# A change to a kernel

A Trainium2 kernel in raw Bass. Each change is traced through the code before it is run; then its result is given, and at the end why.

## The inputs

From the reference program:

~~~python
kernel_name = 'mk_metaformer_d4_conv_nchw512_r4_a529e8'
~~~

The reference program's inputs, by name, type and shape:

~~~text
x: float32 [4, 128, 16, 16]
L0_conv_w_top: float32 [16, 128, 1, 1]
L0_conv_b_top: float32 [16]
L0_conv_w_center: float32 [16, 128, 1, 1]
L0_conv_b_center: float32 [16]
L0_conv_w_bottom: float32 [128, 128, 3, 3]
L0_conv_b_bottom: float32 [128]
L0_conv_w_out: float32 [128, 128, 3, 3]
L0_conv_b_out: float32 [128]
L0_ffn_gate_w: float32 [1, 128, 8]
L0_ffn_experts: float32 [8, 128, 128]
L1_conv_K_w: float32 [49, 128]
L1_conv_K_b: float32 [49]
L1_conv_conv0_w: float32 [128, 128]
L1_conv_conv0_b: float32 [128]
L1_conv_ln_w: float32 [128, 7, 7]
L1_conv_ln_b: float32 [128, 7, 7]
L1_conv_conv1_w: float32 [128, 128]
L1_conv_conv1_b: float32 [128]
L1_ffn_Wg: float32 [128, 8]
L1_ffn_W1: float32 [8, 128, 512]
L1_ffn_W2: float32 [8, 512, 128]
L2_conv_w_offset: float32 [3, 1, 3]
L2_conv_w_deform: float32 [1, 1, 3]
L2_conv_b_deform: float32 [1]
L2_ffn_Wg: float32 [128, 8]
L2_ffn_W1: float32 [8, 128, 512]
L2_ffn_b1: float32 [8, 512]
L2_ffn_W2: float32 [8, 512, 128]
L2_ffn_b2: float32 [8, 128]
L3_conv_conv_w: float32 [128, 1, 1, 1]
L3_conv_scale: float32 [1]
L3_conv_wf: float32 [1]
L3_ffn_w1: float32 [8, 128, 256]
L3_ffn_b1: float32 [8, 256]
L3_ffn_w2: float32 [8, 256, 128]
L3_ffn_b2: float32 [8, 128]
L3_ffn_wg: float32 [128, 8]
L3_ffn_bg: float32 [8]
~~~

## The kernel

This version passes the check below. Parts that the changes do not touch are left out, as marked.

~~~python
from contextlib import ExitStack
import numpy as np
import concourse.bass as bass
from concourse import mybir
F32 = mybir.dt.float32
F32R = mybir.dt.float32r
BF16 = mybir.dt.bfloat16
ALU = mybir.AluOpType
ACT = mybir.ActivationFunctionType
AX = mybir.AxisListType
C = 128
B = 4
SIDE = 16
PIX = SIDE * SIDE
N = B * PIX
HALF = N // 2
TT = N // C
PAD = SIDE + 2
PAB = 16
E = 8
TOPK0 = N // B // E
KW = 7
KK = KW * KW
POOL_T = 5
TH = 0.01
SALIENCY_AREA = 56 * 56
BIG = 3.0e38
GRID = SIDE + KW // 2
FREQ = (GRID * GRID - 1) // 2
QF = -(-(1 + 3 * FREQ) // C)
PARAM = {}
# ... lines 32 to 38 left out
    PARAM[_name] = (sum(c for _, c in PARAM.values()), _cols)
PARAM_COLS = sum(c for _, c in PARAM.values())
CONST = {}
for _name, _cols in [("center", C), ("mean", C), ("eps6", 1), ("eps5", 1), ("ident", C), ("ones", C),
                     ("minus_i", 1), ("shift", 3 * C), ("base", 3 * C)]:
    CONST[_name] = (sum(c for _, c in CONST.values()), _cols)
NORM_CONSTS = CONST["ident"][0]
CONST_COLS = sum(c for _, c in CONST.values())
UNITS = 2 * E
MOE = [
    dict(layer=1, ln=3, q=4, act="Silu", router="Wg1", b1=None, b2=None),
    dict(layer=2, ln=5, q=4, act="Gelu", router="Wg2", b1="L2_b1", b2="L2_b2"),
    dict(layer=3, ln=7, q=2, act="Relu", router="wg3", b1="L3_b1", b2="L3_b2"),
]
START_CLOCK = 7
LAST_COLUMNS = (slice(0, HALF // 2), slice(HALF // 2, HALF))
LN_EPS = ["eps6", "eps5"] * 4
SIGNALS = [
    "x0_loaded", "x1_loaded", "params_loaded", "norm_consts_loaded", "consts_loaded", "wb_loaded", "wo_loaded", "we_loaded", "dft_loaded", "rows_stored", "scores0_in", "scores1_in",
    "moe1_loaded", "moe2_loaded", "moe3_loaded", "stored",
    "borders_zero", "quiet_zero", "wb_split", "wo_split", "we_split", "pool_step",
    "centered", "squared", "variance", "log_var", "rstd", "normed", "norm_hi", "norm_lo",
    "dve_step",
    "proj_done", "top_ready", "center_ready", "scores_done", "score_max", "max_turned", "max_diag", "max_spread",
    "neg_max", "exp_done", "exp_summed", "exp_recip",
    "bottom_done", "bottom_biased", "bottom_turned", "bottom_ready", "mixed", "mix_added", "mix_hi", "mix_lo",
    "out_conv_done", "x1_ready",
    "gates_done", "expert_out", "expert_kept", "sink_in", "sink_sum", "plan_turned", "plan_ready",
    "gate_ready", "gated", "gated_sum", "pool_gated", "pool_sum",
    "picked", "picked_turned", "combined", "combined_turned", "x2_ready",
    "keys_done", "key_max", "key_exp", "key_diag", "key_turned", "key_ready", "img_turned", "img_ready_act", "img_ready_dve",
    "filt_done", "filt_in", "filt0_done", "stat_in", "stat_sum", "filt_rstd_ln", "filt_rstd", "filt_act", "filt1_done", "filt1_ready",
    "img_freq", "img_freq_kept", "filt_freq", "freq_mult", "img_back", "x3_ready",
    "pooled_in", "offset_done", "pos_ready", "dist_done", "hat_ready", "deform_done", "deform_exp", "x5_ready",
    "alpha_in", "one_added", "sal_done", "sal_rectified", "sal_ready", "sal_sig", "x7_ready",
    "logits_done", "exp_in", "exp_out", "routed", "route_turned", "rows_ready",
    "w1_split", "w2_high", "w2_split", "hidden_sums", "hidden", "hidden_hi_act", "hidden_hi_dve", "hidden_lo", "part_sums", "scaled",
    "state_added", "last_sums", "last_scaled", "last_added",
]
def metaformer(nc, dram, out):
    ctx = ExitStack()
    with ctx:
        def sb(name, shape, dt=F32, scope=ctx):
            return scope.enter_context(nc.sbuf_tensor(name, shape, dt))
        s = {name: ctx.enter_context(nc.semaphore(name)) for name in SIGNALS}
        x = sb("x", [C, N])
        xn = sb("xn", [C, N])
        xh = sb("xh", [C, N], F32R)
        xl = sb("xl", [C, N], F32R)
        sq = sb("sq", [C, N])
        rstd = sb("rstd", [C, N])
        par = sb("par", [C, PARAM_COLS])
        cst = sb("cst", [C, CONST_COLS])
        quiet = sb("quiet", [C, 512], BF16)
        wa = sb("wa", [C, E, 1024])
        wb = sb("wb", [C, E, 1024])
        dft_x = sb("dft_x", [C, 2, QF * C])
        dft_k = sb("dft_k", [KK, QF * C])
        dft_o = sb("dft_o", [C, QF, PIX])
        shiftw = sb("shiftw", [C, 3, C])
        small = sb("small", [C, 1024])
        ps = ctx.enter_context(nc.psum_tensor("ps", [C, 8, 512], F32))
        with ExitStack() as scope:
            xp = sb("xp", [C, B, PAD, PAD], scope=scope)
            xph = sb("xph", [C, B, PAD, PAD], F32R, scope)
            xpl = sb("xpl", [C, B, PAD, PAD], F32R, scope)
            yp = sb("yp", [C, B, PAD, PAD], scope=scope)
            w33 = sb("w33", [C, 2, 9 * C], scope=scope)
            w33h = sb("w33h", [C, 2, 9 * C], F32R, scope)
            w33l = sb("w33l", [C, 2, 9 * C], F32R, scope)
            expo = sb("expo", [C, B, 2, PIX], scope=scope)
            bot = sb("bot", [C, N], scope=scope)
            bot_t = sb("bot_t", [C, TT, C], scope=scope)
            top = sb("top", [PAB, N], scope=scope)
            cen = sb("cen", [PAB, N], scope=scope)
            we = sb("we", [C, E * C], scope=scope)
            weh = sb("weh", [C, E * C], F32R, scope)
            wel = sb("wel", [C, E * C], F32R, scope)
        picked = bot[0:E, :]
        with ExitStack() as scope:
            img_t = sb("img_t", [C, TT, C], scope=scope)
            key_d = sb("key_d", [KK, B, KK], scope=scope)
            keye = sb("keye", [KK, N], scope=scope)
            key_t = sb("key_t", [C, TT, KK], scope=scope)
            filt = sb("filt", [C, 4, B, KK], scope=scope)
            filt_t = sb("filt_t", [KK, B * C], scope=scope)
            img_f = sb("img_f", [C, QF, B * C], scope=scope)
            prod_f = sb("prod_f", [C, QF, B * C], scope=scope)
        pos = img_f[:, 0:3, :].rearrange("p a (b c) -> p (a b) c", b=4)
        hat = prod_f[:, 0:3, :].rearrange("p a (b c) -> p (a b) c", b=4)
        spread = img_t[:, 0:4, :]
        fm = sq
        with ExitStack() as scope:
            hid = sb("hid", [C, 2, 4, 512], scope=scope)
            hidh = sb("hidh", [C, 2, 4, 512], F32R, scope)
            hidl = sb("hidl", [C, 2, 4, 512], F32R, scope)
            rows = sb("rows", [E, N], scope=scope)
            scores_all = sb("scores_all", [C, 2, N], scope=scope)
            wst_h = sb("wst_h", [C, 2, 1024], F32R, scope)
            wst_l = sb("wst_l", [C, 2, 1024], F32R, scope)
        parts = rstd
        at = [0]
        def piece(cols, rows=C):
            at[0] += cols
            assert at[0] <= 1024
            return small[0:rows, at[0] - cols:at[0]]
        mx, mx4, mxd, nmx, es, rs = piece(4), piece(1, B), piece(4, B), piece(4), piece(4), piece(4)
        plan, r8, r8b, top8 = piece(64), piece(8), piece(8), piece(8, E)
        pick_w, cnt = piece(64), piece(8)
        kmx, kbias, kes, krs = [piece(4, KK) for _ in range(4)]
        st = piece(4)
        pool4, wpool, gate4 = piece(4), piece(12), piece(4)
        lg, lg2, ew, oh1, oh2, wgt, rem, tops, pair, m8 = [piece(64) for _ in range(9)] + [piece(8)]
        neg_wf, neg_b = piece(1), piece(1)
        gate, share = oh1, oh2
        def p(name, rows=C):
            at0, cols = PARAM[name]
            return par[0:rows, at0:at0 + cols]
        def k(name, rows=C):
            at0, cols = CONST[name]
            return cst[0:rows, at0:at0 + cols]
        ident = k("ident")
        def half(t, h):
            return t[:, h * HALF:(h + 1) * HALF]
        def bank(n, rows=C, cols=512, first=0):
            return ps[0:rows, n, first:first + cols]
        def f32(t):
            return t.bitcast(F32)
        def tiles(t):
            return t.rearrange("p (t e) -> p t e", e=E)
        def over(t, n):
            return t.unsqueeze(2).to_broadcast([t.shape[0], t.shape[1], n])
        def again(t, n):
            return t.unsqueeze(1).to_broadcast([t.shape[0], n, t.shape[1]])
        def inside(t, b):
            return t[:, b, 1:1 + SIDE, 1:1 + SIDE]
        def x_ready(eng, version, h):
            if version == 0:
                eng.wait_ge(s[f"x{h}_loaded"], 16)
            elif version in (4, 6, 8):
                eng.wait_ge(s["state_added"], UNITS * (version // 2 - 1) - 1 + h)
            else:
                eng.wait_ge(s[f"x{version}_ready"], h + 1)
        def wait_count(eng, name, value):
            if not isinstance(value, int) or value > 0:
                eng.wait_ge(s[name], value)
        CHUNKS = [sum(MOE[j]["q"] for j in range(m)) * UNITS for m in range(3)]
        block = ctx.enter_context(nc.Block())
        @block.sync
        def _(sp):
            def load_scores(m, e, q):
                sp.dma_start(scores_all[:, q, :], dram["rows"][m, e:e + 1, :].to_broadcast([C, N])).then_inc(s[f"scores{q}_in"], 16)
            def spread_scores(m):
                sp.wait_ge(s["rows_ready"], 2 * m + 2)
                sp.dma_start(dram["rows"][m], rows[:]).then_inc(s["rows_stored"], 16)
                sp.wait_ge(s["rows_stored"], 16 * (m + 1))
                for q in range(2):
                    wait_count(sp, "scaled", UNITS * m + 2 * (q - 1))
                    load_scores(m, q, q)
                for i in range(E // 2 - 1):
                    for q in range(2):
                        sp.wait_ge(s["scaled"], i * 4 + (UNITS * m + 2 * (q + 1)))
                        load_scores(m, i * 2 + (q + 2), q)
            sp.dma_start(cst[:, 0:NORM_CONSTS], dram["consts"][:, 0:NORM_CONSTS]).then_inc(s["norm_consts_loaded"], 16)
# ... lines 203 to 216 left out
            spread_scores(0)
            sp.wait_ge(s["w2_split"], E)
            sp.dma_start(wa[:, :, 0:512], dram["moe3"]).then_inc(s["moe3_loaded"], 16)
            spread_scores(1)
# ... lines 221 to 227 left out
        def _(pool):
# ... lines 229 to 231 left out
            def split(hi, lo, src, done, n):
                pool.tensor_copy(hi, src).then_inc(s["pool_step"], 1)
                pool.wait_ge(s["pool_step"], n)
                pool.tensor_tensor(lo, src, f32(hi), ALU.subtract).then_inc(done, 1)
# ... lines 236 to 253 left out
            for m, spec in enumerate(MOE):
                src = wb if spec["layer"] == 2 else wa
                unit0 = UNITS * m
                if m == 0:
                    x_ready(pool, 2, 1)
                pool.wait_ge(s[f"moe{spec['layer']}_loaded"], 16)
                def split_half(e, q, first, done):
                    at0, at1 = first * spec["q"] * C, (first + 1) * spec["q"] * C
                    pool.tensor_copy(wst_h[:, q, at0:at1], src[:, e, at0:at1])
                    pool.drain()
                    pool.tensor_tensor(wst_l[:, q, at0:at1], src[:, e, at0:at1], f32(wst_h[:, q, at0:at1]),
                                       ALU.subtract).then_inc(s[done], 1)
                def split_first(e, q):
                    wait_count(pool, "hidden_sums", e * (2 * spec["q"]) + (CHUNKS[m] - 2 * spec["q"]))
                    split_half(e, q, 0, "w1_split")
                def split_second(e, q, high_by_act=False):
                    if high_by_act:
                        at0, at1 = spec["q"] * C, 2 * spec["q"] * C
                        pool.tensor_tensor(wst_l[:, q, at0:at1], src[:, e, at0:at1], f32(wst_h[:, q, at0:at1]),
                                           ALU.subtract).then_inc(s["w2_split"], 1)
                        return
                    wait_count(pool, "part_sums", e * 2 + (unit0 - 2))
                    split_half(e, q, 1, "w2_split")
                def add_parts(e, halves=(0, 1), high_by_act=False):
                    for h in halves:
                        if high_by_act and h == 1:
                            pool.wait_ge(s["w2_high"], e + 1)
                        pool.wait_ge(s["scaled"], e * 2 + (unit0 + h + 1))
                        pool.tensor_tensor(half(x, h), half(x, h), half(parts, h), ALU.add).then_inc(s["state_added"], 1)
                for q in range(2):
# ... lines 284 to 292 left out
        def _(pe):
            def mm3(o, wh, wl, xhi, xlo, start=True, stop=True):
                pe.matmul(o, wh, xhi, start=start, stop=False)
                pe.matmul(o, wl, xhi, start=False, stop=False)
                return pe.matmul(o, wh, xlo, start=False, stop=stop)
            def center(n, h):
                x_ready(pe, n, h)
                pe.matmul(bank(h), k("center"), half(x, h), start=True, stop=True).then_inc(s["centered"], 1)
            def variance(n, h):
                pe.wait_ge(s["squared"], 2 * n + h + 1)
                pe.matmul(bank(2 + h), k("mean"), half(sq, h), start=True, stop=True).then_inc(s["variance"], 1)
            def norm(n, halves=(0, 1)):
                for h in halves:
                    center(n, h)
                for h in halves:
                    variance(n, h)
            def keep_clock(n, b):
                for _ in range(n):
                    pe.matmul(bank(b), quiet[:, 0:C], quiet[:], start=True, stop=True)
# ... lines 312 to 334 left out
            def scores(b):
                pe.wait_ge(s["top_ready"], b // 2 + 1)
                pe.wait_ge(s["center_ready"], b // 2 + 1)
                if b == 0:
                    pe.wait_ge(s["top_ready"], 2)
                    pe.wait_ge(s["center_ready"], 2)
                for j in range(2):
                    last = pe.matmul(bank(b, cols=PIX, first=j * PIX), top[:, b * PIX + j * C:b * PIX + (j + 1) * C],
                                     cen[:, b * PIX:(b + 1) * PIX], start=True, stop=True)
                last.then_inc(s["scores_done"], 1)
            def turn_max():
                pe.wait_ge(s["consts_loaded"], 16)
                pe.wait_ge(s["score_max"], B)
                pe.transpose(bank(6, B, C), mx, ident).then_inc(s["max_turned"], 1)
            def spread_max():
                pe.wait_ge(s["max_diag"], 1)
                pe.matmul(bank(6, cols=B, first=256), k("ones", B), mxd, start=True, stop=True).then_inc(s["max_spread"], 1)
# ... lines 352 to 370 left out
            def gates(h):
                pe.wait_ge(s["normed"], 3 + h)
                if h == 0:
                    pe.wait_ge(s["x1_ready"], 1)
                for t in range(4 * h, 4 * h + 4):
                    last = pe.matmul(bank(4, cols=E, first=t * E), xn[:, t * C:(t + 1) * C], p("gate_w"), start=True, stop=True)
                return last
# ... lines 378 to 388 left out
            def expert_rows(n):
                t, g = divmod(n, 2)
                if n >= 4:
                    pe.wait_ge(s["expert_kept"], n - 3)
                o = bank(ring[n % 4])
                cols, ecols = slice(t * C, (t + 1) * C), slice(g * 512, (g + 1) * 512)
                pe.matmul(o, xh[:, cols], weh[:, ecols], start=True, stop=False)
                pe.matmul(o, xh[:, cols], wel[:, ecols], start=False, stop=False)
                pe.matmul(o, xl[:, cols], weh[:, ecols], start=False, stop=True).then_inc(s["expert_out"], 1)
# ... lines 398 to 433 left out
            def img_pieces(*numbers):
                for n in numbers:
                    q, j = divmod(n, 2)
                    if n == 8:
                        pe.wait_ge(s["img_freq_kept"], 1)
                    ins = pe.matmul(bank(q % 4), dft_x[:, j, q * C:(q + 1) * C],
                                    img_t.rearrange("p (b j) c -> p j b c", j=2)[:, j], start=(j == 0), stop=(j == 1))
                    if j == 1:
                        ins.then_inc(s["img_freq"], 1)
# ... lines 443 to 472 left out
            img_pieces(8, 9)
            pe.wait_ge(s["filt1_ready"], 1)
            fring = [5, 6, 7]
            def filt_freq(q):
                if q >= 3:
                    pe.wait_ge(s["freq_mult"], q - 2)
                pe.matmul(bank(fring[q % 3]), dft_k[:, q * C:(q + 1) * C], filt_t[:], start=True, stop=True).then_inc(s["filt_freq"], 1)
            filt_freq(0)
            filt_freq(1)
            pe.wait_ge(s["img_freq_kept"], QF)
            for q in range(QF):
                if q + 2 < QF:
                    filt_freq(q + 2)
                pe.wait_ge(s["freq_mult"], q + 1)
                for b in range(B):
                    last = pe.matmul(bank(b, cols=PIX), prod_f[:, q, b * C:(b + 1) * C], dft_o[:, q, :],
                                     start=(q == 0), stop=(q == QF - 1))
                    if q == QF - 1 and b % 2:
                        last.then_inc(s["img_back"], 1)
            def mixture(m):
                spec = MOE[m]
                q_n, n = spec["q"], spec["ln"]
                sets = 4 // q_n
                norm(n)
                keep_clock(5, 7)
                for h in range(2):
                    pe.wait_ge(s["normed"], 2 * n + h + 1)
                    for t in range(4 * h, 4 * h + 4):
                        last = pe.matmul(bank(4, cols=E, first=t * E), xn[:, t * C:(t + 1) * C], p(spec["router"]),
                                         start=True, stop=True)
                last.then_inc(s["logits_done"], 1)
                def front(e, h, q, peeled=False):
                    if h == 0:
                        pe.wait_ge(s["w1_split"], e + (E * m + 1))
                    for f in range(q_n):
                        if not peeled and (sets == 1 or not isinstance(e, int) or e > 0):
                            wait_count(pe, "hidden", e * (2 * q_n) + (CHUNKS[m] + q_n * (h - sets) + f + 1))
                        mm3(bank(h % sets * q_n + f), wst_h[:, q, f * C:(f + 1) * C], wst_l[:, q, f * C:(f + 1) * C],
                            half(xh, h), half(xl, h)).then_inc(s["hidden_sums"], 1)
                def back(e, h, q, columns=(slice(0, HALF),)):
                    wait_count(pe, "scaled", e * 2 + (UNITS * m + h - (3 if m else 1)))
                    if h == 0:
                        pe.wait_ge(s["w2_split"], e + (E * m + 1))
                    for cols in columns:
                        o = bank(6 - 2 * q + h)
                        if cols is not columns[-1]:
                            pe.wait_ge(s["scaled"], UNITS * (m + 1) - 3)
                            o = bank(6)
                        for f in range(q_n):
                            pe.wait_ge(s["hidden_lo"], e * (2 * q_n) + (CHUNKS[m] + q_n * h + f + 1))
                            first = (q_n + f) * C
                            last = mm3(o[:, cols], wst_h[:, q, first:first + C], wst_l[:, q, first:first + C],
                                       hidh[:, h, f, cols], hidl[:, h, f, cols], start=(f == 0), stop=(f == q_n - 1))
                        last.then_inc(s["part_sums" if cols is columns[-1] else "last_sums"], 1)
                def expert(e, q):
                    front(e, 1, q)
                    back(e, 0, q)
                    front(e + 1, 0, 1 - q)
                    back(e, 1, q)
                pe.wait_ge(s["norm_hi"], 4 + 2 * m + 1)
                pe.wait_ge(s["norm_lo"], 4 + 2 * m + 1)
                front(0, 0, 0, peeled=True)
                pe.wait_ge(s["norm_hi"], 4 + 2 * m + 2)
                pe.wait_ge(s["norm_lo"], 4 + 2 * m + 2)
                front(0, 1, 0)
                pe.wait_ge(s["routed"], m + 1)
                for t in range(TT):
                    last = pe.transpose(bank(4 + t // 4, E, C, t % 4 * C), wgt[:, t * E:(t + 1) * E], ident)
                    if t % 4 == 3:
                        last.then_inc(s["route_turned"], 1)
                back(0, 0, 0)
                front(1, 0, 1)
                pe.wait_ge(s["rows_ready"], 2 * m + 2)
                back(0, 1, 0)
                for i in range(E // 2 - 1):
                    for q in range(2):
                        expert(i * 2 + (1 + q), 1 - q)
                front(E - 1, 1, 1)
                back(E - 1, 0, 1)
                back(E - 1, 1, 1, LAST_COLUMNS)
            mixture(0)
            norm(4)
            keep_clock(10, 7)
            for b in range(B):
                if b % 2 == 0:
                    pe.wait_ge(s["pooled_in"], b // 2 + 1)
                    if b:
                        pe.wait_ge(s["normed"], 10)
                pe.matmul(bank(b if b in (0, 3) else 7 - b, cols=3 * C), spread[:, b, :], shiftw.rearrange("p k i -> p (k i)"),
                          start=True, stop=True).then_inc(s["offset_done"], 1)
            for b in range(B):
                keep_clock(3, 7)
                pe.wait_ge(s["hat_ready"], b + 1)
                for j in range(3):
                    last = pe.matmul(bank(2 - b // 2, cols=1, first=b), hat[:, 3 * b + j, :], wpool[:, 3 * b + j:3 * b + j + 1],
                                     start=(j == 0), stop=(j == 2))
                if b % 2:
                    last.then_inc(s["deform_done"], 1)
            keep_clock(3, 7)
            mixture(1)
            norm(6)
            keep_clock(10, 7)
            for b in range(B):
                if b == 2:
                    keep_clock(1, 7)
                if b % 2 == 0:
                    pe.wait_ge(s["alpha_in"], b // 2 + 1)
# ... lines 580 to 586 left out
        def _(act):
            def norm(n, split=None):
                if n == 0:
                    act.wait_ge(s["norm_consts_loaded"], 16)
                if n in (0, 4, 6):
                    act.preload_act_table_set("natural_log_exp_and_others")
                def square(h):
                    act.wait_ge(s["centered"], 2 * n + h + 1)
                    act.activation(half(sq, h), bank(h), ACT.Square).then_inc(s["squared"], 1)
                def inverse_root(h):
                    act.wait_ge(s["variance"], 2 * n + h + 1)
                    act.activation(half(rstd, h), bank(2 + h), ACT.Ln, bias=k(LN_EPS[n])).then_inc(s["log_var"], 1)
                    act.wait_ge(s["log_var"], 2 * n + h + 1)
                    act.activation(half(rstd, h), half(rstd, h), ACT.Exp, scale=-0.5).then_inc(s["rstd"], 1)
                def high_part(h):
                    if split is not None:
                        act.wait_ge(s["normed"], 2 * n + h + 1)
                        act.activation(half(xh, h), half(xn, h), ACT.Copy).then_inc(s["norm_hi"], 1)
                if n == 1:
                    for h in range(2):
                        square(h)
                        inverse_root(h)
                        high_part(h)
                else:
                    for work in (square, inverse_root, high_part):
                        for h in range(2):
                            work(h)
                            if n == 7 and work is square and h == 0:
                                act.preload_act_table_set("natural_log_exp_and_others")
            norm(0)
            for h in range(2):
                act.wait_ge(s["normed"], h + 1)
                act.activation(xph[:, 2 * h:2 * h + 2].rearrange("p b y x -> p (b y x)"),
                               xp[:, 2 * h:2 * h + 2].rearrange("p b y x -> p (b y x)"), ACT.Copy).then_inc(s["norm_hi"], 1)
            for h in range(2):
                act.wait_ge(s["proj_done"], 2 * h + 1)
                act.activation(half(top, h), bank(h, PAB), ACT.Identity, bias=p("b_top", PAB)).then_inc(s["top_ready"], 1)
            def bottom_bias(h):
                act.wait_ge(s["bottom_done"], h + 1)
                act.activation(half(bot, h), bank(4 + h), ACT.Identity, bias=p("b_bottom")).then_inc(s["bottom_biased"], 1)
            bottom_bias(0)
            for b in range(B):
                act.wait_ge(s["neg_max"], 1)
                act.activation(expo[:, b].rearrange("p j n -> p (j n)"), bank(b), ACT.Exp, bias=nmx[:, b:b + 1],
                               accum_out=es[:, b:b + 1]).then_inc(s["exp_done"], 1)
            bottom_bias(1)
            for h in range(2):
                act.wait_ge(s["mix_added"], 2 * h + 2)
                act.activation(xph[:, 2 * h:2 * h + 2].rearrange("p b y x -> p (b y x)"),
                               yp[:, 2 * h:2 * h + 2].rearrange("p b y x -> p (b y x)"), ACT.Copy).then_inc(s["mix_hi"], 1)
            norm(1, split=1)
            for n in range(2 * TT):
                act.wait_ge(s["expert_out"], n + 1)
                t, g = divmod(n, 2)
                act.activation(wb[:, t, g * 512:(g + 1) * 512], bank([0, 1, 6, 7][n % 4]), ACT.Copy).then_inc(s["expert_kept"], 1)
            act.wait_ge(s["expert_kept"], 2 * TT)
            act.wait_ge(s["gate_ready"], 1)
            for e in range(E):
                for t in range(POOL_T):
                    y = wb[:, t, e * C:(e + 1) * C]
                    last = act.activation(y, y, ACT.Copy, scale=gate[:, t * E + e:t * E + e + 1])
                last.then_inc(s["gated"], 1)
            norm(2)
            for b in range(B):
                if b % 2 == 0:
                    act.wait_ge(s["key_max"], b // 2 + 1)
                act.activation(keye[:, b * PIX:(b + 1) * PIX], bank(4 + b // 2, KK, PIX, b % 2 * PIX), ACT.Exp,
                               bias=kbias[:, b:b + 1], accum_out=kes[:, b:b + 1]).then_inc(s["key_exp"], 1)
                if b == 1:
                    act.wait_ge(s["img_turned"], 1)
                    act.activation(img_t[:, 0:4, :].rearrange("p t c -> p (t c)"), bank(6), ACT.Copy).then_inc(s["img_ready_act"], 1)
            for q in range(QF):
                act.wait_ge(s["img_freq"], q + 1)
                act.activation(img_f[:, q, :], bank(q % 4), ACT.Copy).then_inc(s["img_freq_kept"], 1)
                if q == 2:
                    act.wait_ge(s["stat_sum"], 2)
                    act.activation(st, bank(7, cols=B, first=B), ACT.Ln, bias=k("eps5"), scale=1.0 / (C * KK)).then_inc(s["filt_rstd_ln"], 1)
                    act.wait_ge(s["filt_rstd_ln"], 1)
                    act.activation(st, st, ACT.Exp, scale=-0.5).then_inc(s["filt_rstd"], 1)
            def mixture(m):
                spec = MOE[m]
                q_n, n = spec["q"], spec["ln"]
                func = {"Silu": ACT.Silu, "Gelu": ACT.Gelu, "Relu": ACT.Relu}[spec["act"]]
                norm(n, split=1)
                def route_exp():
                    act.wait_ge(s["exp_in"], m + 1)
                    act.activation(ew, lg2, ACT.Exp).then_inc(s["exp_out"], 1)
                if spec["act"] != "Relu":
                    route_exp()
                def hidden(e, h, after_first=None):
                    wait_count(act, "part_sums", e * 2 + (UNITS * m + h - 1))
                    for f in range(q_n):
                        chunk = e * (2 * q_n) + (CHUNKS[m] + q_n * h + f + 1)
                        act.wait_ge(s["hidden_sums"], chunk)
                        bias = 0.0
                        if spec["b1"]:
                            bias = p(spec["b1"])[:, e * q_n + f:e * q_n + f + 1]
                        act.activation(hid[:, h, f, :], bank(h % (4 // q_n) * q_n + f), func, bias=bias).then_inc(s["hidden"], 1)
                        if f == 0 and after_first:
                            after_first()
                        if f % 2 == 0:
                            act.wait_ge(s["hidden"], chunk)
                            act.activation(hidh[:, h, f, :], hid[:, h, f, :], ACT.Copy).then_inc(s["hidden_hi_act"], 1)
                hidden(0, 0, after_first=route_exp if spec["act"] == "Relu" else None)
                hidden(0, 1)
                if spec["layer"] == 3:
                    for h in range(2):
                        act.wait_ge(s["route_turned"], 2 * m + h + 1)
                        act.activation(half(rows, h), bank(4 + h, E), ACT.Copy).then_inc(s["rows_ready"], 1)
                def second_high(e, q):
                    at0, at1 = q_n * C, 2 * q_n * C
                    act.wait_ge(s["part_sums"], e * 2 + (UNITS * m - 2))
                    act.activation(wst_h[:, q, at0:at1], wa[:, e, at0:at1], ACT.Copy).then_inc(s["w2_high"], 1)
                for i in range(E // 2 - 1):
                    for q in range(2):
                        for h in range(2):
                            hidden(i * 2 + (1 + q), h)
                        if spec["layer"] == 3:
                            second_high(i * 2 + (2 + q), q)
                for h in range(2):
                    hidden(E - 1, h)
            mixture(0)
            norm(4)
            def gate_exp(h):
                act.wait_ge(s["deform_done"], h + 1)
                act.activation(gate4[:, 2 * h:2 * h + 2], bank(2 - h, cols=2, first=2 * h), ACT.Exp, bias=neg_b,
                               scale=-1.0).then_inc(s["deform_exp"], 1)
            for b in range(B):
                act.wait_ge(s["pos_ready"], b + 1)
                seg = pos[:, 3 * b:3 * b + 3, :].rearrange("p a c -> p (a c)")
                act.activation(seg, seg, ACT.Abs, bias=k("minus_i")).then_inc(s["dist_done"], 1)
                act.wait_ge(s["dist_done"], b + 1)
                act.activation(hat[:, 3 * b:3 * b + 3, :].rearrange("p a c -> p (a c)"), seg, ACT.Relu,
                               bias=1.0, scale=-1.0).then_inc(s["hat_ready"], 1)
                if b >= 2:
                    gate_exp(b - 2)
            mixture(1)
            norm(6)
            act.preload_act_table_set("sigmoid_and_others")
# ... lines 726 to 732 left out
        def _(dve):
            steps = [0]
            def step(ins):
                steps[0] += 1
                ins.then_inc(s["dve_step"], 1)
                dve.wait_ge(s["dve_step"], steps[0])
            def norm(n, split=None):
                for h in range(2):
                    norm_half(n, h)
                if split is not None:
                    for h in range(2):
                        norm_low(n, h, split)
            def norm_half(n, h):
                dve.wait_ge(s["rstd"], 2 * n + h + 1)
                if n == 0:
                    dve.wait_ge(s["borders_zero"], 1)
                    dve.tensor_tensor(xp[:, 2 * h:2 * h + 2, 1:1 + SIDE, 1:1 + SIDE],
                                      bank(h).rearrange("p (b y x) -> p b y x", b=2, y=SIDE),
                                      half(rstd, h).rearrange("p (b y x) -> p b y x", b=2, y=SIDE),
                                      ALU.mult).then_inc(s["normed"], 1)
                else:
                    dve.tensor_tensor(half(xn, h), bank(h), half(rstd, h), ALU.mult).then_inc(s["normed"], 1)
            def norm_low(n, h, split):
                dve.wait_ge(s["norm_hi"], split + h + 1)
                dve.wait_ge(s["normed"], 2 * n + h + 1)
                dve.tensor_tensor(half(xl, h), half(xn, h), f32(half(xh, h)), ALU.subtract).then_inc(s["norm_lo"], 1)
# ... lines 759 to 785 left out
            step(dve.tensor_scalar(neg_wf, p("wf"), -1.0, None, ALU.mult))
            step(dve.memset(pair, -BIG))
            step(dve.tensor_scalar(neg_b, p("b_deform"), -1.0, None, ALU.mult))
            for g in range(2):
# ... lines 790 to 871 left out
            dve.wait_ge(s["key_turned"], 1)
            dve.tensor_copy(key_t.rearrange("p t k -> p (t k)"), bank(4, cols=TT * KK)).then_inc(s["key_ready"], 1)
            dve.wait_ge(s["filt_done"], 1)
            f0, f1, f2, f3 = [filt[:, j] for j in range(4)]
            def flat(t):
                return t.rearrange("p b k -> p (b k)")
            dve.tensor_copy(flat(f0), bank(5, cols=B * KK)).then_inc(s["filt_in"], 1)
            dve.wait_ge(s["filt0_done"], 1)
            step(dve.tensor_scalar(flat(f1), bank(6, cols=B * KK), p("conv0_b"), None, ALU.add))
            dve.tensor_reduce(st, f1, AX.X, ALU.add).then_inc(s["stat_in"], 1)
            dve.wait_ge(s["stat_sum"], 1)
            step(dve.scalar_tensor_tensor(f1, over(bank(7, cols=B), KK), 1.0 / (C * KK), f1, ALU.mult, ALU.subtract))
            step(dve.tensor_tensor(f2, f1, f1, ALU.mult))
            dve.tensor_reduce(st, f2, AX.X, ALU.add).then_inc(s["stat_in"], 1)
            step(dve.scalar_tensor_tensor(f0, f1, -1.0, again(p("ln_w"), B), ALU.mult, ALU.mult))
            dve.wait_ge(s["filt_rstd"], 1)
            for b in range(B):
                last = dve.scalar_tensor_tensor(f1[:, b], f0[:, b], st[:, b:b + 1], p("ln_b"), ALU.mult, ALU.add)
            step(last)
            dve.tensor_scalar(flat(f3), flat(f1), 0.0, None, ALU.max).then_inc(s["filt_act"], 1)
            dve.wait_ge(s["filt1_done"], 1)
            dve.tensor_tensor(filt_t.rearrange("p (b c) -> p b c", b=B), bank(4, KK).rearrange("p (b c) -> p b c", b=B),
                              again(p("conv1_b", KK), B), ALU.add).then_inc(s["filt1_ready"], 1)
            for q in range(QF):
                dve.wait_ge(s["filt_freq"], q + 1)
                dve.wait_ge(s["img_freq_kept"], q + 1)
                dve.tensor_tensor(prod_f[:, q, :], bank([5, 6, 7][q % 3]), img_f[:, q, :], ALU.mult).then_inc(s["freq_mult"], 1)
            for h in range(2):
                dve.wait_ge(s["img_back"], h + 1)
                dve.tensor_tensor(half(x, h).rearrange("p (b n) -> p b n", b=2), ps[:, 2 * h:2 * h + 2, 0:PIX],
                                  half(x, h).rearrange("p (b n) -> p b n", b=2), ALU.add).then_inc(s["x3_ready"], 1)
            def mixture(m):
                spec = MOE[m]
                q_n, n = spec["q"], spec["ln"]
                def front(e, h, chunks=range(q_n)):
                    for f in chunks:
                        pair = e * q_n + (CHUNKS[m] // 2 + (q_n * h + f) // 2 + 1)
                        if f % 2 == 1:
                            dve.wait_ge(s["hidden"], e * (2 * q_n) + (CHUNKS[m] + q_n * h + f + 1))
                            dve.tensor_copy(hidh[:, h, f, :], hid[:, h, f, :]).then_inc(s["hidden_hi_dve"], 1)
                            dve.wait_ge(s["hidden_hi_dve"], pair)
                        else:
                            dve.wait_ge(s["hidden_hi_act"], pair)
                        dve.tensor_tensor(hidl[:, h, f, :], hid[:, h, f, :], f32(hidh[:, h, f, :]),
                                          ALU.subtract).then_inc(s["hidden_lo"], 1)
                norm(n, split=4 + 2 * m)
                dve.wait_ge(s["logits_done"], m + 1)
                if spec["layer"] == 3:
                    step(dve.tensor_tensor(tiles(lg), tiles(bank(4, cols=64)), again(p("bg3"), TT), ALU.add))
                else:
                    step(dve.tensor_copy(lg, bank(4, cols=64)))
                def largest():
                    for t in range(TT):
                        last = dve.max(tops[:, t * E:(t + 1) * E], lg[:, t * E:(t + 1) * E])
                        if t < TT - 1:
                            last.then_inc(s["dve_step"], 1)
                            steps[0] += 1
                    step(last)
                if spec["layer"] == 2:
                    step(dve.tensor_reduce(m8, tiles(lg), AX.X, ALU.max))
                else:
                    largest()
                first = m8 if spec["layer"] == 2 else tiles(tops)[:, :, 0]
                dve.tensor_tensor(tiles(lg2), tiles(lg), over(first, E), ALU.subtract).then_inc(s["exp_in"], 1)
                if spec["layer"] == 2:
                    dve.wait_ge(s["exp_out"], m + 1)
                    step(dve.tensor_reduce(r8, tiles(ew), AX.X, ALU.add))
                    step(dve.reciprocal(r8b, r8))
                    step(dve.tensor_tensor(tiles(lg), tiles(ew), over(r8b, E), ALU.mult))
                    largest()
                step(dve.tensor_copy(tiles(pair)[:, :, 0:2], tiles(tops)[:, :, 0:2]))
                for t in range(TT):
                    last = dve.match_replace(oh1[:, t * E:(t + 1) * E], pair[:, t * E:(t + 1) * E], lg[:, t * E:(t + 1) * E], BIG)
                    if t < TT - 1:
                        last.then_inc(s["dve_step"], 1)
                        steps[0] += 1
                step(last)
                dve.wait_ge(s["exp_out"], m + 1)
                values = lg if spec["layer"] == 2 else ew
                step(dve.scalar_tensor_tensor(wgt, oh1, BIG, values, ALU.is_equal, ALU.mult))
                step(dve.tensor_reduce(r8, tiles(wgt), AX.X, ALU.add))
                if spec["layer"] == 2:
                    step(dve.tensor_scalar(r8, r8, 1e-6, None, ALU.add))
                step(dve.reciprocal(r8b, r8))
                dve.tensor_tensor(tiles(wgt), tiles(wgt), over(r8b, E), ALU.mult).then_inc(s["routed"], 1)
                front(0, 0, range(q_n // 2))
                if spec["layer"] != 3:
                    for h in range(2):
                        dve.wait_ge(s["route_turned"], 2 * m + h + 1)
                        dve.tensor_copy(half(rows, h), bank(4 + h, E)).then_inc(s["rows_ready"], 1)
                front(0, 0, range(q_n // 2, q_n))
                def back(e, h, q, loads):
                    score = scores_all[:, q, :]
                    unit = e * 2 + (UNITS * m + h + 1)
                    dve.wait_ge(s["part_sums"], unit)
                    dve.wait_ge(s[f"scores{q}_in"], loads)
                    wait_count(dve, "state_added", e * 2 + (UNITS * m + h - 1))
                    if spec["b2"]:
                        dve.scalar_tensor_tensor(half(parts, h), bank(6 - 2 * q + h), p(spec["b2"])[:, e:e + 1], half(score, h),
                                                 ALU.add, ALU.mult).then_inc(s["scaled"], 1)
                    else:
                        dve.tensor_tensor(half(parts, h), bank(6 - 2 * q + h), half(score, h), ALU.mult).then_inc(s["scaled"], 1)
                def expert(e, q, loads):
                    front(e, 1)
                    back(e, 0, q, loads)
                    front(e + 1, 0)
                    back(e, 1, q, loads)
                loads0 = 16 * (E // 2 * m + 1)
                front(0, 1)
                front(1, 0)
                back(0, 0, 0, loads0)
                back(0, 1, 0, loads0)
                for i in range(E // 2 - 1):
                    expert(i * 2 + 1, 1, i * 16 + loads0)
                    expert(i * 2 + 2, 0, i * 16 + (loads0 + 16))
                loads = 16 * (E // 2) * (m + 1)
                front(E - 1, 1)
                back(E - 1, 0, 1, loads)
                dve.wait_ge(s["state_added"], UNITS * (m + 1) - 2)
                dve.wait_ge(s["scaled"], UNITS * (m + 1) - 1)
                dve.tensor_tensor(half(x, 0), half(x, 0), half(parts, 0), ALU.add).then_inc(s["state_added"], 1)
                for cols in LAST_COLUMNS:
                    last = cols is LAST_COLUMNS[-1]
                    if last:
                        dve.wait_ge(s["part_sums"], UNITS * (m + 1))
                    else:
                        dve.wait_ge(s["last_sums"], m + 1)
                    sums, part = bank(5 if last else 6)[:, cols], half(parts, 1)[:, cols]
                    weight, state = half(scores_all[:, 1, :], 1)[:, cols], half(x, 1)[:, cols]
                    if spec["b2"]:
                        ins = dve.scalar_tensor_tensor(part, sums, p(spec["b2"])[:, E - 1:E], weight, ALU.add, ALU.mult)
                    else:
                        ins = dve.tensor_tensor(part, sums, weight, ALU.mult)
                    if last:
                        ins.then_inc(s["scaled"], 1)
                        dve.wait_ge(s["scaled"], UNITS * (m + 1))
                        dve.wait_ge(s["last_added"], m + 1)
                    else:
                        ins.then_inc(s["last_scaled"], 1)
                        dve.wait_ge(s["last_scaled"], m + 1)
                    dve.tensor_tensor(state, state, part, ALU.add).then_inc(s["state_added" if last else "last_added"], 1)
            def norm_and_pool(n, h):
                norm_half(n, h)
                dve.wait_ge(s["normed"], 2 * n + h + 1)
                step(dve.tensor_reduce(pool4[:, 2 * h:2 * h + 2], half(xn, h).rearrange("p (b n) -> p b n", b=2), AX.X, ALU.add))
                return pool4[:, 2 * h:2 * h + 2], spread[:, 2 * h:2 * h + 2, :]
# ... lines 1018 to 1024 left out
            for b in range(B):
                dve.wait_ge(s["offset_done"], b + 1)
                seg = pos[:, 3 * b:3 * b + 3, :].rearrange("p a c -> p (a c)")
                step(dve.tensor_tensor(seg, bank(b if b in (0, 3) else 7 - b, cols=3 * C), k("base"), ALU.add))
                dve.tensor_scalar(seg, seg, 0.0, C - 1.0, ALU.max, ALU.min).then_inc(s["pos_ready"], 1)
            for h in range(2):
# ... lines 1031 to 1051 left out
def constants():
# ... lines 1053 to 1071 left out
    def rows(first, a, b, c):
        n = first.shape[0]
        return np.concatenate([first, a, b, c, np.zeros((n, pad))], 1)
    to_x = rows(np.ones((PIX, 1)), ar + ai, ar, ai)
    to_k = rows(np.ones((KK, 1)), br, bi - br, br + bi)
    re, im = 2 * ar, 2 * ai
    back = rows(np.ones((PIX, 1)), re + im, im, -re).T / GRID ** 2
    f32 = np.float32
    return {
        "consts": packed,
        "dft_x": np.ascontiguousarray(to_x.reshape(2, C, QF * C).transpose(1, 0, 2)).astype(f32),
        "dft_k": np.ascontiguousarray(to_k).astype(f32),
        "dft_o": np.ascontiguousarray(back.reshape(QF, C, PIX).transpose(1, 0, 2)).astype(f32),
    }
def laid_out(a):
    def col(v, rows=C):
        m = np.zeros((C, v.shape[-1] if v.ndim > 1 else 1), np.float32)
        m[:v.shape[0]] = v.reshape(v.shape[0], -1)
        return m
    def every(v):
        v = np.asarray(v).reshape(1, -1)
        return np.broadcast_to(v, (C, v.shape[1]))
# ... lines 1094 to 1108 left out
    def experts(w1, w2, q):
        return np.concatenate([w1.transpose(1, 0, 2), w2.reshape(E, q, C, C).transpose(2, 0, 1, 3).reshape(C, E, q * C)], 2)
# ... lines 1111 to 1120 left out
def kernel(**inputs):
# ... lines 1122 to 1126 left out
    for name, v in given.items():
        v = np.ascontiguousarray(v)
        arrays[f"in_{name}"] = v
        dram[name] = nc.dram_tensor(f"in_{name}", v.shape, mybir.dt.from_np(v.dtype), kind="ExternalInput").ap()
    dram["rows"] = nc.dram_tensor("rows_scratch", (len(MOE), E, N), F32, kind="Internal").ap()
    out = nc.dram_tensor("out_0", (B, C, PIX), F32, kind="ExternalOutput").ap()
# ... lines 1133 to 1136 left out
~~~

## The check

Each version is built for the chip and then run in the instruction-level simulator with its race detector on. The run must end, and the outputs must be finite and agree with the reference within bounds. A version can fail by a data race, a semaphore race, a deadlock, NaN or inf, wrong values, a read of memory that it has not written, or a refusal by the build. The simulator fills memory that was never written with NaN and refuses most reads of bytes that still belong to an earlier tile.

## Change 1, to the kernel above

~~~diff
--- before.py
+++ after.py
@@ -72,7 +72,7 @@
     "pooled_in", "offset_done", "pos_ready", "dist_done", "hat_ready", "deform_done", "deform_exp", "x5_ready",
     "alpha_in", "one_added", "sal_done", "sal_rectified", "sal_ready", "sal_sig", "x7_ready",
     "logits_done", "exp_in", "exp_out", "routed", "route_turned", "rows_ready",
-    "w1_split", "w2_high", "w2_split", "hidden_sums", "hidden", "hidden_hi_act", "hidden_hi_dve", "hidden_lo", "part_sums", "scaled",
+    "w1_split", "w2_high", "w2_split", "hidden_sums", "hidden", "hidden_hi_act", "hidden_lo", "part_sums", "scaled",
     "state_added", "last_sums", "last_scaled", "last_added",
 ]
 def metaformer(nc, dram, out):
@@ -129,7 +129,6 @@
         spread = img_t[:, 0:4, :]
         fm = sq
         with ExitStack() as scope:
-            hid = sb("hid", [C, 2, 4, 512], scope=scope)
             hidh = sb("hidh", [C, 2, 4, 512], F32R, scope)
             hidl = sb("hidl", [C, 2, 4, 512], F32R, scope)
             rows = sb("rows", [E, N], scope=scope)
@@ -506,7 +505,7 @@
                         pe.wait_ge(s["w1_split"], e + (E * m + 1))
                     for f in range(q_n):
                         if not peeled and (sets == 1 or not isinstance(e, int) or e > 0):
-                            wait_count(pe, "hidden", e * (2 * q_n) + (CHUNKS[m] + q_n * (h - sets) + f + 1))
+                            wait_count(pe, "hidden_lo", e * (2 * q_n) + (CHUNKS[m] + q_n * (h - sets) + f + 1))
                         mm3(bank(h % sets * q_n + f), wst_h[:, q, f * C:(f + 1) * C], wst_l[:, q, f * C:(f + 1) * C],
                             half(xh, h), half(xl, h)).then_inc(s["hidden_sums"], 1)
                 def back(e, h, q, columns=(slice(0, HALF),)):
@@ -535,12 +534,12 @@
                 pe.wait_ge(s["norm_hi"], 4 + 2 * m + 2)
                 pe.wait_ge(s["norm_lo"], 4 + 2 * m + 2)
                 front(0, 1, 0)
+                back(0, 0, 0)
                 pe.wait_ge(s["routed"], m + 1)
                 for t in range(TT):
                     last = pe.transpose(bank(4 + t // 4, E, C, t % 4 * C), wgt[:, t * E:(t + 1) * E], ident)
                     if t % 4 == 3:
                         last.then_inc(s["route_turned"], 1)
-                back(0, 0, 0)
                 front(1, 0, 1)
                 pe.wait_ge(s["rows_ready"], 2 * m + 2)
                 back(0, 1, 0)
@@ -681,12 +680,11 @@
                         bias = 0.0
                         if spec["b1"]:
                             bias = p(spec["b1"])[:, e * q_n + f:e * q_n + f + 1]
-                        act.activation(hid[:, h, f, :], bank(h % (4 // q_n) * q_n + f), func, bias=bias).then_inc(s["hidden"], 1)
+                        sums = bank(h % (4 // q_n) * q_n + f)
+                        act.activation(hidh[:, h, f, :], sums, func, bias=bias).then_inc(s["hidden_hi_act"], 1)
+                        act.activation(sums, sums, func, bias=bias).then_inc(s["hidden"], 1)
                         if f == 0 and after_first:
                             after_first()
-                        if f % 2 == 0:
-                            act.wait_ge(s["hidden"], chunk)
-                            act.activation(hidh[:, h, f, :], hid[:, h, f, :], ACT.Copy).then_inc(s["hidden_hi_act"], 1)
                 hidden(0, 0, after_first=route_exp if spec["act"] == "Relu" else None)
                 hidden(0, 1)
                 if spec["layer"] == 3:
@@ -905,14 +903,10 @@
                 q_n, n = spec["q"], spec["ln"]
                 def front(e, h, chunks=range(q_n)):
                     for f in chunks:
-                        pair = e * q_n + (CHUNKS[m] // 2 + (q_n * h + f) // 2 + 1)
-                        if f % 2 == 1:
-                            dve.wait_ge(s["hidden"], e * (2 * q_n) + (CHUNKS[m] + q_n * h + f + 1))
-                            dve.tensor_copy(hidh[:, h, f, :], hid[:, h, f, :]).then_inc(s["hidden_hi_dve"], 1)
-                            dve.wait_ge(s["hidden_hi_dve"], pair)
-                        else:
-                            dve.wait_ge(s["hidden_hi_act"], pair)
-                        dve.tensor_tensor(hidl[:, h, f, :], hid[:, h, f, :], f32(hidh[:, h, f, :]),
+                        chunk = e * (2 * q_n) + (CHUNKS[m] + q_n * h + f + 1)
+                        dve.wait_ge(s["hidden_hi_act"], chunk)
+                        dve.wait_ge(s["hidden"], chunk)
+                        dve.tensor_tensor(hidl[:, h, f, :], bank(h % (4 // q_n) * q_n + f), f32(hidh[:, h, f, :]),
                                           ALU.subtract).then_inc(s["hidden_lo"], 1)
                 norm(n, split=4 + 2 * m)
                 dve.wait_ge(s["logits_done"], m + 1)
@@ -933,6 +927,7 @@
                     largest()
                 first = m8 if spec["layer"] == 2 else tiles(tops)[:, :, 0]
                 dve.tensor_tensor(tiles(lg2), tiles(lg), over(first, E), ALU.subtract).then_inc(s["exp_in"], 1)
+                front(0, 0)
                 if spec["layer"] == 2:
                     dve.wait_ge(s["exp_out"], m + 1)
                     step(dve.tensor_reduce(r8, tiles(ew), AX.X, ALU.add))
@@ -954,12 +949,10 @@
                     step(dve.tensor_scalar(r8, r8, 1e-6, None, ALU.add))
                 step(dve.reciprocal(r8b, r8))
                 dve.tensor_tensor(tiles(wgt), tiles(wgt), over(r8b, E), ALU.mult).then_inc(s["routed"], 1)
-                front(0, 0, range(q_n // 2))
                 if spec["layer"] != 3:
                     for h in range(2):
                         dve.wait_ge(s["route_turned"], 2 * m + h + 1)
                         dve.tensor_copy(half(rows, h), bank(4 + h, E)).then_inc(s["rows_ready"], 1)
-                front(0, 0, range(q_n // 2, q_n))
                 def back(e, h, q, loads):
                     score = scores_all[:, q, :]
                     unit = e * 2 + (UNITS * m + h + 1)
~~~

### Trace

1. Hunks in order.
 - `SIGNALS`: `hidden_hi_dve` goes.
 - Scope 3: `hid` (16384 bytes per partition) goes, so `hidh`, `hidl`, `rows`, `scores_all`, `wst_h`, `wst_l` move down.
 - PE `front`: bank reuse (banks 0-3) waits on `hidden_lo` instead of `hidden`, same count.
 - PE `mixture`: `back(0, 0, 0)` (bank 6) moves before the `routed` wait and the transposes into banks 4-5.
 - ACT `hidden`: writes `hidh` from the bank, then writes the function over the bank itself; the Copy and its wait go.
 - DVE `front`: waits `hidden_hi_act` and `hidden`, then subtracts `hidh` from the bank.
 - DVE: `front(0, 0)` follows `exp_in`; its two later halves go.

2. Operands. `act.activation(sums, sums, func, bias=bias)` reads and writes fp32 PSUM, which the Trainium skill's PSUM page allows for ScalarE at 4-byte dtypes. `bank(...)` minus `f32(hidh)` has one PSUM input and one SBUF input, so the one-PSUM-input limit holds. `hidh` is F32R, rounded on write by ACT as the Copy did. The bank then holds func(sum) in fp32, so `hidl` = func(sum) - rounded func(sum), the same quantity as before.

3. Does the second activation spoil the first one's input? The first reads the bank into `hidh`; the second overwrites the bank. Both are on ACT, whose queue is strict FIFO; this is write-after-read with each element streamed in order, and the second never reads anything the first wrote. The skill's stale-data measurement concerns read-after-write. No value is lost.

4. Counts. Each chunk gives one `hidden_hi_act`, one `hidden`, one `hidden_lo`. For m=0 (q_n=4), `CHUNKS` = 0: e=0 h=0 gives chunks 1-4, e=0 h=1 gives 5-8, e=7 h=1 gives 61-64. For m=1 `CHUNKS` = 64, and for m=2 it is 128 with four chunks per expert, ending at 160. The old `pair` counts for `hidden_hi_act` have no remaining printed user.

5. Is a PE bank overwrite ordered after the DVE read? With one set (m=0), `front(0,1)` waits `hidden_lo` f+1 = 1-4, the readers of banks 0-3 by (0,0). `front(1,0)` waits 8-4+f+1 = 5-8, the readers of (0,1). `front(7,1)` waits 57-60, (7,0). With two sets (m=2), `front(1,0)` waits 4+128-4+f+1 = 129-130, banks 0-1 of (0,0); `front(7,1)` waits 28+128+0+f+1 = 157-158, (6,1). `hidden_lo` follows both ACT accesses through the DVE waits, so all three engines on a bank are separated.

6. Next mixture's first use. `center` writes banks 0-1 after `state_added`; PE itself has already waited for the last `hidden_lo` in `back(E - 1, 1, 1, LAST_COLUMNS)`. Peeled `front(0,0)` follows `norm_lo`, which comes after both DVE reads of the normalisation banks.

7. Reuse of `hidh` and `hidl`. ACT `hidden(e,h)` waits `part_sums` 2e+16m+h-1, which is back(e-1,h): for (1,0) it is 1, for (7,1) it is 14, and for m=1 (0,1) it is 16. DVE writes `hidl` only after `hidden` of that chunk, so the same PE readers are finished.

8. Does the earlier DVE `front(0,0)` deadlock? For m=0: DVE raises `exp_in`, then waits `hidden` 1-4. ACT does `route_exp` on that increment, then takes `hidden_sums` from peeled PE `front(0,0)`, whose inputs `norm_hi`/`norm_lo` are already done. PE `front(0,1)` waits `hidden_lo` 1-4, which DVE supplies now, before `routed`; with the old DVE place it would still have come, only later. For m=2, ACT does chunk 129, then `route_exp`, whose `exp_in` already exists; then chunk 130. DVE next reaches `exp_out`. Both proceed.

9. Does the moved `back(0,0,0)` close a cycle? It needs `hidden_lo` 1-4, `w2_split` 1, and for m=1 `scaled` 13, from the previous mixture. None depends on `routed`. Pool's prologue order is left out; the printed helpers for unit 0 wait only on prior-mixture counts. PE then waits `routed`, transposes, and DVE (or ACT for m=2, after `hidden(0,1)`) produces `rows_ready`. For m=0 and m=1 DVE `front(0,1)` follows `route_turned`, and PE `front(1,0)` follows the transposes. Open.

10. Steady state, m=0, e=1: PE front(1,1) needs `hidden_lo` 9-12. DVE did front(1,0) before back(0,0), and ACT (1,0) waited only `part_sums` 1, already issued. PE front(2,0) needs 13-16, DVE front(1,1), which precedes DVE back(1,0). The last trip has the same order. For m=2, `second_high(2,0)` waits `part_sums` +2, given by back(0,1). No cycle.

11. Do the shifted addresses land on live bytes? The three scopes share one base. Scope 2: `img_t` 0-4096, then smaller tensors to 15728, `img_f` 15728-25968, `prod_f` 25968-36208 (QF = 5), barring padding. New scope 3: `hidh` 0-16384, `hidl` 16384-32768, `rows` 32768-36864, `scores_all` 36864-45056, `wst_h` to 53248, `wst_l` to 61440.

12. Pool fills `wst_*` early in m=0, while scope 2 is live; 45056 is above 36208. From scope 1, `wst_l` now covers `bot` (56576-60672), hence `picked`; Pool first does `x_ready(pool, 2, 1)`, and x2 comes after the combine that uses `picked`. `rows` covers the tail of `prod_f`, last read by PE before `img_back`, hence before mixture 0.

13. Between mixtures: `spread` (0-2048) lies on `hidh`, `pos` (15728-21872) on the end of `hidh` and on `hidl`, `hat` (25968-32112) on `hidl`. DVE has waited for `part_sums` 16 before that phase, so PE readers are finished. In mixture 1 the writes follow `hidden_sums`, after PE's deform matmuls and ACT's own use of `pos`. `rows` and `scores_all` miss these bytes. The exact `spread` writer is left out, though printed users are ordered.

14. Forecast: no fault follows from the printed lines. The riskiest new access is the DVE read of a sum bank that PE refills; `wait_count(pe, "hidden_lo", ...)` closes it. Remaining doubt lies in the unordered same-engine pair on the bank and in left-out writers. The run is expected to pass.

Verdict before the run: it passes the check (chance of passing: 83 in 100).

### Result

The version passed the check. It also gave the right result on a Trainium2 chip.

## Why change 1 passed

A near version deadlocked:

~~~text
DeadlockException: Deadlock detected!
simulate(): machine quiescent with 40 timeline(s) still parked — deadlock:
  core 0 I-171: parked on SemWait { wait: SyncWait { sync_type: semaphore, id: 219, ant_name: Some("hidden_sums"), wait_mode: sem_ge_imm, wait_value: Some(8), wait_reg: None }, receive_overhead_ns: 35 }
  core 0 I-2676: parked on SemWait { wait: SyncWait { sync_type: semaphore, id: 219, ant_name: Some("hidden_sums"), wait_mode: sem_ge_imm, wait_value: Some(7), wait_reg: None }, receive_overhead_ns: 8 }
[cut]
~~~

From that version to this one:

~~~diff
--- before.py
+++ after.py
@@ -535,4 +535,5 @@
                 pe.wait_ge(s["norm_lo"], 4 + 2 * m + 2)
                 front(0, 1, 0)
+                back(0, 0, 0)
                 pe.wait_ge(s["routed"], m + 1)
                 for t in range(TT):
@@ -540,5 +541,4 @@
                     if t % 4 == 3:
                         last.then_inc(s["route_turned"], 1)
-                back(0, 0, 0)
                 front(1, 0, 1)
                 pe.wait_ge(s["rows_ready"], 2 * m + 2)
@@ -928,4 +928,5 @@
                 first = m8 if spec["layer"] == 2 else tiles(tops)[:, :, 0]
                 dve.tensor_tensor(tiles(lg2), tiles(lg), over(first, E), ALU.subtract).then_inc(s["exp_in"], 1)
+                front(0, 0)
                 if spec["layer"] == 2:
                     dve.wait_ge(s["exp_out"], m + 1)
@@ -949,10 +950,8 @@
                 step(dve.reciprocal(r8b, r8))
                 dve.tensor_tensor(tiles(wgt), tiles(wgt), over(r8b, E), ALU.mult).then_inc(s["routed"], 1)
-                front(0, 0, range(q_n // 2))
                 if spec["layer"] != 3:
                     for h in range(2):
                         dve.wait_ge(s["route_turned"], 2 * m + h + 1)
                         dve.tensor_copy(half(rows, h), bank(4 + h, E)).then_inc(s["rows_ready"], 1)
-                front(0, 0, range(q_n // 2, q_n))
                 def back(e, h, q, loads):
                     score = scores_all[:, q, :]
~~~

The most fragile place is the new PE wait for bank reuse. For m=0 the single bank set makes `front(0, 1, 0)` wait for `hidden_lo` 1, 2, 3 and 4, and PE reaches its transposes only afterwards. DVE must therefore finish all four chunks before it waits for `route_turned`. The added `front(0, 0)` right after `exp_in` does that.

The near version kept `front(0, 0, range(q_n // 2))` before the `route_turned` wait and `front(0, 0, range(q_n // 2, q_n))` after it. DVE then gave only `hidden_lo` 1 and 2. PE issued 4 + 2 = 6 chunk sums and stopped at `hidden_lo` 3. DVE stopped at `route_turned`, which PE had yet to raise. The message fits: `hidden_sums` never reaches 7 or 8. I-2676, waiting for 7, is likely ACT's seventh chunk; I-171, waiting for 8, is likely Pool's `split_first` for expert 2. The message names neither the engines nor the cycle.

The original kernel had the same DVE split, but PE waited on `hidden`, which ACT raised without waiting for DVE's `front`. For m=2 there are two bank sets, so `front(0, 1, 0)` has no such wait. The deciding rule, that no engine may wait for a count whose producer waits on a later instruction of that engine, comes from the code's waits.

The trace in hindsight. The forecast was right. Step 8 decided it: it found that DVE now supplies `hidden_lo` 1-4 before `routed`.

Step 8 is false in "with the old DVE place it would still have come, only later": counts 3 and 4 would never come, because their DVE work followed `route_turned`. Step 5 is false in "`front(7,1)` waits 157-158": 28+128+2*(1-2)+f+1 gives 155-156, which are the chunks of (6,1).

Steps 9, 12 and 13 leaned on left-out lines. The simulator and the chip both gave right results, so the doubt in step 14 about ACT's pair on one bank met no failure.

To carry over. When a bank-reuse wait moves from one engine's semaphore to another engine's, check that the new producer reaches every awaited count before it waits on anything the waiting engine issues later; partial loops such as `range(q_n // 2)` need a count for each half.
